# A change to a kernel

A Trainium2 kernel in raw Bass. Each change is traced through the code before it is run; then its result is given, and at the end why.

## The inputs

The reference program's inputs, by name, type and shape:

~~~text
x: float32 [64, 128, 256]
adj: float32 [64, 128, 128]
nodemask: float32 [64, 128]
L0_gnn_Wqk: float32 [256, 512]
L0_gnn_Wv: float32 [256, 256]
L0_ffn_W_gate: float32 [256, 8]
L0_ffn_b_gate: float32 [8]
L0_ffn_W_thr: float32 [256, 1]
L0_ffn_b_thr: float32 [1]
L0_ffn_W_exp: float32 [8, 256, 256]
L0_ffn_b_exp: float32 [8, 256]
L1_gnn_W1: float32 [256, 256]
L1_gnn_b1: float32 [256]
L1_gnn_W2: float32 [256, 256]
L1_gnn_b2: float32 [256]
L1_gnn_W3: float32 [256, 256]
L1_gnn_b3: float32 [256]
L1_ffn_expert_weights: float32 [2048, 2]
L1_ffn_expert_indices: int32 [2048, 2]
L1_ffn_w1: float32 [8, 256, 1024]
L1_ffn_w2: float32 [8, 1024, 256]
~~~

## The kernel

This version passes the check below. Parts that the changes do not touch are left out, as marked.

~~~python
from contextlib import ExitStack
import concourse.bass as bass
from concourse import mybir
ALU = mybir.AluOpType
ACT = mybir.ActivationFunctionType
AX = mybir.AxisListType
F32 = mybir.dt.float32
F32R = mybir.dt.float32r
I32 = mybir.dt.int32
P = 128
EPS = 1e-5
MAX_THRESHOLD = 0.25
ENGINES = 5
# ... lines 14 to 24 stand in the diff
def pairs_of_graphs(eng, body, first, last):
# ... lines 26 to 31 stand in the diff
    pe.matmul(out, lhs_hi, rhs_lo, start=False, stop=False)
    return pe.matmul(out, lhs_hi, rhs_hi, start=False, stop=last)
def build(nc, x, adj, nodemask, Wqk, Wv, W_gate, b_gate, W_thr, b_thr, W_exp, b_exp,
          W1, b1, W2, b2, W3, b3, moe_weights, moe_indices, moe_w1, moe_w2, out):
    B, N, D = x.shape
    A = Wqk.shape[1] // 2
    E = W_gate.shape[1]
    ME, _, F = moe_w1.shape
    T, TOP = moe_indices.shape
    KD = D // P
    KF = F // P
    TT = T // P
    SLOTS = 256
    HALVES = SLOTS // P
    TILES = (T * TOP + ME * (SLOTS - 1)) // SLOTS
# ... lines 47 to 53 stand in the diff
    with ctx:
        def sb(name, shape, dt=F32, stack=ctx):
            return stack.enter_context(nc.sbuf_tensor(name, shape, dt))
        sems = {}
        def sem(name):
            if name not in sems:
                sems[name] = ctx.enter_context(nc.semaphore(name))
            return sems[name]
        bank = [ctx.enter_context(nc.psum_tensor(f"bank{i}", [P, 512], F32)) for i in range(8)]
        ident = sb("ident", [P, P])
        ones = sb("ones", [P, P])
        below = sb("below", [P, P])
        zeros = sb("zeros", [P, D])
        wraw = sb("wraw", [P, 2 * KD * F])
        wsplit = sb("wsplit", [P, 4 * KD * F], F32R)
        gnn_hi = sb("gnn_hi", [P, 3 * KD * D], F32R)
        gnn_lo = sb("gnn_lo", [P, 3 * KD * D], F32R)
        NGATE = E + 2
        gate_raw = sb("gate_raw", [P, KD * NGATE])
        gate_hi = sb("gate_hi", [P, KD * NGATE], F32R)
        gate_lo = sb("gate_lo", [P, KD * NGATE], F32R)
        gate_bias = sb("gate_bias", [P, E + 1])
        bexp = sb("bexp", [E, D])
# ... lines 77 to 81 left out
        p_all = sb("p_all", [P, B])
        ri_i = sb("ri_i", [P, NG], I32)
        rw = sb("rw", [P, NG])
        ri_f = sb("ri_f", [P, NG])
        ends = [sb(f"ends{i}", [P, ME]) for i in range(2)]
        counts = sb("counts", [P, ME])
        ntiles = sb("ntiles", [P, ME])
        base = sb("base", [P, ME])
        steps_i = sb("steps_i", [P, MAXT], I32)
        steps_f = sb("steps_f", [P, MAXT])
        tiles_i = sb("tiles_i", [P, TILES], I32)
        tiles_f = sb("tiles_f", [P, TILES])
        slot_f = sb("slot_f", [P, NG])
        slot_i = sb("slot_i", [P, NG], I32)
        texp_f = sb("texp_f", [P, TILES])
        texp_i = sb("texp_i", [P, TILES], I32)
        phase1 = ExitStack()
        adjin = [sb(f"adjin{i}", [P, P], F32, phase1) for i in range(2)]
        adjTm = [sb(f"adjTm{i}", [P, P], F32, phase1) for i in range(2)]
# ... lines 101 to 106 stand in the diff
        x2b = [sb(f"x2b_{i}", [P, D]) for i in range(2)]
        xo = [sb(f"xo{i}", [P, D]) for i in range(2)]
        pv = sb("pv", [P, D])
        odd = sb("odd", [P, D])
        even = sb("even", [P, D])
        bias_sb = sb("bias_sb", [P, D])
        xin = [sb(f"xin{i}", [P, D]) for i in range(2)]
        stats = sb("stats", [P, 6])
        mv = sb("mv", [P, 2])
        veps = sb("veps", [P, 1])
        rstd = sb("rstd", [P, 1])
        statsb = sb("statsb", [P, 6])
        mvb = sb("mvb", [P, 2])
        vepsb = sb("vepsb", [P, 1])
        rstdb = sb("rstdb", [P, 1])
        minus_half = sb("minus_half", [P, 1])
        xn = [sb(f"xn{i}", [P, D]) for i in range(2)]
        wcol = [sb(f"wcol{i}", [P, 1]) for i in range(2)]
        xT_hi = [sb(f"xT_hi{i}", [P, D], F32R) for i in range(2)]
        xT_lo = [sb(f"xT_lo{i}", [P, D], F32R) for i in range(2)]
        yT_hi = sb("yT_hi", [P, D], F32R)
        yT_lo = sb("yT_lo", [P, D], F32R)
        gneg = sb("gneg", [P, E + 1])
        gmin = sb("gmin", [P, 1])
        ge = sb("ge", [P, E])
        gesum = sb("gesum", [P, 1])
        gtanh = sb("gtanh", [P, 1])
        gthr = sb("gthr", [P, 1])
        gad = sb("gad", [P, E])
        gsel = sb("gsel", [P, E])
        gsum = sb("gsum", [P, 1])
        gri = sb("gri", [P, 1])
        gw = [sb(f"gw{i}", [P, E]) for i in range(2)]
        gwT = sb("gwT", [E, P])
        adjTs = [sb(f"adjTs{i}", [P, P]) for i in range(2)]
        sup = [sb(f"sup{i}", [P, D]) for i in range(3)]
        hid = [sb(f"hid{i}", [P, D]) for i in range(2)]
        hid_hi = [sb(f"hid_hi{i}", [P, D], F32R) for i in range(2)]
        hid_lo = [sb(f"hid_lo{i}", [P, D], F32R) for i in range(2)]
        sx = sb("sx", [P, D])
        sidx = sb("sidx", [P, TOP], I32)
        wmx = sb("wmx", [B, 1])
        wneg = sb("wneg", [B, 1])
        wrow = sb("wrow", [B, P])
        wsm = sb("wsm", [B, 1])
        wrc = sb("wrc", [B, 1])
        prow = sb("prow", [B, P])
        early = ExitStack()
        v_all = sb("v_all", [P, B * D], F32, early)
        adjT_all = sb("adjT_all", [P, B * P], F32, early)
        early.close()
        late = ExitStack()
        mx = sb("mx", [P, HALVES * D], F32, late)
        mxn = sb("mxn", [P, HALVES * D], F32, late)
        mT_hi = sb("mT_hi", [P, KD * SLOTS], F32R, late)
        mT_lo = sb("mT_lo", [P, KD * SLOTS], F32R, late)
        hf = [sb(f"hf{i}", [P, 512], F32, late) for i in range(KF // 2)]
        h_hi = [sb(f"h_hi{i}", [P, KF * SLOTS], F32R, late) for i in range(2)]
        h_lo = [sb(f"h_lo{i}", [P, KF * SLOTS], F32R, late) for i in range(2)]
        my = sb("my", [P, HALVES * D], F32, late)
# ... lines 167 to 173 left out
        qkv_raw = sb("qkv_raw", [P, KD * (2 * A + D)], F32, setup)
# ... lines 175 to 177 left out
        onehot = sb("onehot", [P, ME * NG], F32, setup)
        scan = [sb(f"scan{i}", [P, ME * NG], F32, setup) for i in range(2)]
        ranks = sb("ranks", [P, ME * NG], F32, setup)
        cmp_n = sb("cmp_n", [P, ME * MAXT], F32, setup)
        cmp_t = sb("cmp_t", [P, TILES * ME], F32, setup)
# ... lines 183 to 185 left out
        HW = KD * F
# ... lines 187 to 189 left out
        oh3 = onehot[:, :].rearrange("p (e g) -> p e g", e=ME)
        sc3 = [s[:, :].rearrange("p (e g) -> p e g", e=ME) for s in scan]
        rk3 = ranks[:, :].rearrange("p (e g) -> p e g", e=ME)
        CHUNKS = 2 * HW // D
        HIGH_FROM, LOW_FROM = 6, 8
        block = ctx.enter_context(nc.Block())
        def phase_end(eng, k):
            eng.drain().then_inc(sem("phase_done"), 1)
            eng.wait_ge(sem("phase_done"), ENGINES * k)
        def steps_of_tiles(eng, step):
            last_pair = (TILES - 2) // 2 * 2
            step(Graph(1, 0, 1))
            pairs_of_graphs(eng, step, 2, last_pair)
            for n in range(last_pair, TILES):
                step(Graph(n, n // 2, n % 2))
        def has_next(g, ahead):
            return not isinstance(g.n, int) or g.n + ahead < TILES
        def own_wait(eng, *waits):
# ... lines 208 to 217 stand in the diff
            _, mean_var, veps, rs = bufs
            own_wait(pool, (sem(name + "_step"), n * 2 + 2))
            nc.gpsimd.tensor_scalar(veps[:, :], mean_var[:, 1:2], EPS, None, ALU.add).then_inc(
                sem(name + "_veps"), 1)
            pool.wait_ge(sem(name + "_veps"), n + 1)
            nc.gpsimd.tensor_tensor(rs[:, :], veps[:, :], minus_half[:, :], ALU.pow).then_inc(
                sem(name + "_rstd"), 1)
        def norm_apply(dve, src, dst, bufs, name, n):
            _, mean_var, _, rs = bufs
            dve.wait_ge(sem(name + "_rstd"), n + 1)
            nc.vector.tensor_scalar(dst, src, mean_var[:, 0:1], rs[:, 0:1], ALU.subtract, ALU.mult).then_inc(
                sem(name + "_normed"), 1)
        LNA, LNB = (stats, mv, veps, rstd), (statsb, mvb, vepsb, rstdb)
        @block.sync
        def _(sp):
            sp.dma_start(qkv_raw[:, 0:KD * 2 * A].rearrange("p (k n) -> p k n", k=KD),
                         Wqk.rearrange("(k p) n -> p k n", p=P)).then_inc(sem("qkv_in"), 16)
            sp.dma_start(qkv_raw[:, KD * 2 * A:].rearrange("p (k n) -> p k n", k=KD),
                         Wv.rearrange("(k p) n -> p k n", p=P)).then_inc(sem("qkv_in"), 16)
            sp.dma_start(mask_rows[:, :], nodemask).then_inc(sem("mask_in"), 16)
            sp.dma_start(ri_i[:, :].rearrange("p (c k) -> p c k", k=TOP),
                         moe_indices.rearrange("(c p) k -> p c k", p=P)).then_inc(sem("route_in"), 16)
            sp.dma_start(rw[:, :].rearrange("p (c k) -> p c k", k=TOP),
                         moe_weights.rearrange("(c p) k -> p c k", p=P)).then_inc(sem("route_w_in"), 16)
            for l, w in enumerate((W1, W2, W3)):
                sp.dma_start(gnn_raw[:, l * KD * D:(l + 1) * KD * D].rearrange("p (k n) -> p k n", k=KD),
                             w.rearrange("(k p) n -> p k n", p=P)).then_inc(sem("gnn_in"), 16)
            sp.wait_ge(sem("gate_zeroed"), 1)
            gr = gate_raw[:, :].rearrange("p (k n) -> p k n", k=KD)
            sp.dma_start(gr[:, :, 0:E], W_gate.rearrange("(k p) n -> p k n", p=P)).then_inc(sem("gate_in"), 16)
            sp.dma_start(gr[:, :, E:E + 1], W_thr.rearrange("(k p) n -> p k n", p=P), allow_slow_non_contiguous=True).then_inc(sem("gate_in"), 16)
            sp.dma_start(gate_bias[:, 0:E], b_gate.partition_broadcast(P)).then_inc(sem("gate_in"), 16)
            sp.dma_start(gate_bias[:, E:E + 1], b_thr.partition_broadcast(P)).then_inc(sem("gate_in"), 16)
            sp.dma_start(bexp[:, :], b_exp).then_inc(sem("bias_in"), 16)
            sp.dma_start(b3_all[:, :], b3.partition_broadcast(P)).then_inc(sem("bias_in"), 16)
            for l, b in enumerate((b1, b2)):
# ... lines 254 to 262 stand in the diff
            def load_and_zero(g):
                load1(g)
                sp.dma_start(xg[bass.ds((g.n - 2) * P, P), :], zeros[:, :]).then_inc(sem("slots_zeroed"), 16)
            for n in range(2):
                load1(Graph(n, 0, n))
            wv = wraw[:, :].rearrange("p (k e n) -> p k e n", k=KD, e=E)
            for e in range(E):
                sp.dma_start(wv[:, :, e, :], W_exp[e].rearrange("(k p) n -> p k n", p=P)).then_inc(
# ... lines 271 to 278 stand in the diff
                sp.dma_start(xin[g.par][:, :], x[bass.ds(g.n, 1)].rearrange("o p d -> (o p) d")).then_inc(
                    sem(f"x_in{g.par}"), 16)
            def store(g):
                sp.wait_ge(sem("x3_ready"), g.n + 1)
                sp.dma_start(out[bass.ds(g.n, 1)].rearrange("o p d -> (o p) d"), xo[g.par][:, :]).then_inc(
                    sem(f"x3_out{g.par}"), 16)
# ... lines 285 to 291 stand in the diff
            store(Graph(B - 5, B // 2 - 3, 1))
            store(Graph(B - 4, B // 2 - 2, 0))
            def load_rows(j):
                for h in range(HALVES):
                    wait_from(sp, sem(f"m{h}_normed"), j)
                sp.dma_start(mx[:, :].rearrange("p (h d) -> p h d", h=HALVES),
                             xg[bass.ds(j * SLOTS, SLOTS), :].rearrange("(h p) d -> p h d", p=P)).then_inc(
                    sem("rows_in"), 16)
            def load_w1(j):
                e = sp.value_load(texp_i[0:1, bass.ds(j, 1)], min_val=0, max_val=ME - 1)
                wait_from(sp, sem("w1_split"), j)
                sp.dma_start(wraw[:, 0:HW].rearrange("p (k n) -> p k n", k=KD),
                             moe_w1[bass.ds(e, 1)].rearrange("o (k p) n -> p (o k) n", p=P)).then_inc(
                    sem("w1_in"), 16)
            def load_w2(j):
                e = sp.value_load(texp_i[0:1, bass.ds(j, 1)], min_val=0, max_val=ME - 1)
                wait_from(sp, sem("w2_split"), j)
                sp.dma_start(wraw[:, HW:2 * HW].rearrange("p (k n) -> p k n", k=KF),
                             moe_w2[bass.ds(e, 1)].rearrange("o (k p) n -> p (o k) n", p=P)).then_inc(
                    sem("w2_in"), 16)
            def store_tile(j):
                sp.wait_ge(sem("y_ready"), j + 1)
                sp.dma_start(yg[bass.ds(j * SLOTS, SLOTS), :].rearrange("(h p) d -> p h d", p=P),
                             my[:, :].rearrange("p (h d) -> p h d", h=HALVES)).then_inc(sem("y_out"), 16)
            def tile_step(g):
# ... lines 317 to 321 left out
                if not (isinstance(g.n, int) and g.n == 1):
# ... lines 323 to 335 left out
            store_tile(TILES - 2)
            store_tile(TILES - 1)
            def load_x3(g):
                wait_from(sp, sem("f1"), (g.n - 1) * 2)
                sp.dma_start(fx[g.par][:, :].rearrange("p (o d) -> p o d", o=2),
                             out[bass.ds(g.n * 2, 2)].rearrange("o p d -> p o d")).then_inc(
                    sem(f"fx_in{g.par}"), 16)
            def store_sum(g):
                sp.wait_ge(sem("f2"), (g.n + 1) * 2)
                sp.dma_start(out[bass.ds(g.n * 2, 2)].rearrange("o p d -> p o d"),
                             fo[g.par][:, :].rearrange("p (o d) -> p o d", o=2)).then_inc(
                    sem(f"fo_out{g.par}"), 16)
            def pair_step(g):
                load_x3(g)
                store_sum(g.plus(-2))
# ... lines 351 to 354 left out
            sp.wait_ge(sem("y_out"), 16 * TILES)
            pairs_of_graphs(sp, pair_step, 2, TT // 2)
# ... lines 357 to 361 left out
        def _(pool):
            nc.gpsimd.memset(gate_raw[:, :], 0.0).then_inc(sem("gate_zeroed"), 1)
            nc.gpsimd.memset(minus_half[:, :], -0.5).then_inc(sem("minus_half_set"), 1)
            nc.gpsimd.memset(zeros[:, :], 0.0).then_inc(sem("zeroed"), 1)
# ... lines 366 to 375 left out
            nc.gpsimd.iota(tiles_i[:, :], pattern=[[1, TILES]], base=0, channel_multiplier=0).then_inc(
# ... lines 377 to 384 left out
            def rstd_and_weights(n):
                norm_rstd(pool, LNA, "a", n)
                c = n - LOW_FROM
                pool.wait_ge(sem("experts_hi"), c + 1)
                nc.gpsimd.tensor_tensor(wsplit[:, bass.ds(c * D + 2 * HW, D)], wraw[:, bass.ds(c * D, D)],
                                        wsplit[:, bass.ds(c * D, D)].bitcast(F32), ALU.subtract).then_inc(
                    sem("experts_split"), 1)
            pool.wait_ge(sem("minus_half_set"), 1)
            for n in range(LOW_FROM):
                norm_rstd(pool, LNA, "a", n)
            with pool.Fori(LOW_FROM, LOW_FROM + CHUNKS) as n:
                rstd_and_weights(n)
            with pool.Fori(LOW_FROM + CHUNKS, B) as n:
                norm_rstd(pool, LNA, "a", n)
            phase_end(pool, 2)
            def split_hidden(l, g):
                pool.wait_ge(sem(f"hid{l}_ready"), g.n + 1)
                wait_from(pool, sem(f"sup{l + 1}_done"), g.n)
                nc.gpsimd.tensor_tensor(hid_lo[l][:, :], hid[l][:, :], hid_hi[l][:, :].bitcast(F32),
# ... lines 404 to 410 stand in the diff
            def add_b3(g):
                pool.wait_ge(sem("combined"), g.n * 9 + 9)
                wait_from(pool, sem("x3_ready"), g.n - 1)
                nc.gpsimd.tensor_tensor(x2b[g.par][:, :], x2[g.par][:, :], b3_all[:, :], ALU.add).then_inc(
                    sem("x2b_ready"), 1)
            def step(g, a=True, nxt=True, nx2=True, b1=True, b2=True, routed=None):
                if b1:
                    add_b3(g.plus(-1))
                if nx2:
                    attend(g.plus(2))
                if b2:
                    split_hidden(1, g.plus(-2))
                if routed is not None:
                    (scatter if g.par else route)(routed)
                if b1:
                    split_hidden(0, g.plus(-1))
                if nx2:
                    norm_rstd(pool, LNA, "c", g.n + 2)
                if a:
                    norm_rstd(pool, LNB, "d", g.n)
            def route(c):
                own_wait(pool, (sem("scattered"), c * (16 * TOP)))
                pool.dma_start(sx[:, :], out[bass.ds(c, 1)].rearrange("o p d -> (o p) d")).then_inc(
                    sem("sx_in"), 16)
                nc.gpsimd.tensor_copy(sidx[:, :], slot_i[:, bass.ds(c * TOP, TOP)]).then_inc(sem("sidx_ready"), 1)
            def scatter(c):
                own_wait(pool, (sem("sx_in"), (c + 1) * 16), (sem("sidx_ready"), c + 1))
                for k in range(TOP):
                    nc.gpsimd.indirect_dma_start(
                        out=xg[:, :], out_offset=bass.IndirectOffsetOnAxis(ap=sidx[:, k:k + 1], axis=0),
# ... lines 441 to 443 left out
            norm_rstd(pool, LNA, "c", 0)
            attend(Graph(1, 0, 1))
            norm_rstd(pool, LNA, "c", 1)
            step(Graph(0, 0, 0), b1=False, b2=False)
            step(Graph(1, 0, 1), b2=False)
            pairs_of_graphs(pool, step, 2, LEAD)
            for par in range(2):
                pool.wait_ge(sem(f"x3_out{par}"), 16 * (TT // 2))
            pool.wait_ge(sem("slots_zeroed"), 16 * TILES * HALVES)
            def routed_pair(half):
                g = Graph(half * 2, half, 0)
                step(g, routed=half - LEAD // 2)
                step(g.plus(1), routed=half - LEAD // 2)
            routed_pair(LEAD // 2)
            with pool.Fori(LEAD // 2 + 1, LEAD // 2 + TT) as half:
                routed_pair(half)
            pairs_of_graphs(pool, step, LEAD + 2 * TT, B - 2)
# ... lines 461 to 463 left out
            def rstd_rows(j):
                for h in range(HALVES):
                    norm_rstd(pool, (LNA, LNB)[h], f"m{h}", j)
# ... lines 467 to 483 left out
            def gather(g):
                own_wait(pool, (sem(f"fy_in{g.par}_0"), g.half * (16 * TOP)),
                         (sem(f"fy_in{g.par}_1"), g.half * (16 * TOP)), (sem("f2"), (g.n - 1) * 2))
                nc.gpsimd.tensor_copy(fslot[g.par][:, :], slot_i[:, bass.ds(g.n * (2 * TOP), 2 * TOP)]).then_inc(
                    sem("gidx_ready"), 1)
                own_wait(pool, (sem("gidx_ready"), g.n + 1))
                for k in range(2 * TOP):
                    nc.gpsimd.indirect_dma_start(
                        out=fy[g.par][k][:, :], out_offset=None, in_=yg[:, :],
                        in_offset=bass.IndirectOffsetOnAxis(ap=fslot[g.par][:, k:k + 1], axis=0)).then_inc(
                        sem(f"fy_in{g.par}_{k // TOP}"), 16)
            own_wait(pool, (sem("y_out"), 16 * TILES))
            gather(Graph(0, 0, 0))
            gather(Graph(1, 0, 1))
            pairs_of_graphs(pool, gather, 2, TT // 2)
        @block.scalar
        def _(act):
            def copy_const(dst, src, name):
                return nc.scalar.copy(dst, src).then_inc(sem(name), 1)
# ... lines 503 to 507 left out
            copy_const(mvf[:, :, D:2 * D], qkv_raw[:, KD * 2 * A:].rearrange("p (k n) -> p k n", k=KD), "mv_kept")
# ... lines 509 to 518 left out
            def first(g):
# ... lines 520 to 522 left out
                nc.scalar.copy(adjT_all[:, bass.ds(g.n * P, P)], bank[2 + g.par][:, 0:P]).then_inc(
                    sem("adjT_kept"), 1)
                wait_from(act, sem("agg_done"), g.n - 1)
                nc.scalar.activation(adjTm[g.par][:, :], bank[2 + g.par][:, 0:P], ACT.Copy,
                                     scale=mask_all[:, bass.ds(g.n, 1)]).then_inc(sem("adjTm_ready"), 1)
            def second(g):
# ... lines 529 to 532 left out
                nc.scalar.copy(v_all[:, bass.ds(g.n * D, D)], bank[4 + g.par][:, D:2 * D]).then_inc(
                    sem("v_kept"), 1)
            def both(g):
                first(g)
                second(g.plus(-1))
            first(Graph(0, 0, 0))
            both(Graph(1, 0, 1))
            def both_and_weights(g):
                both(g)
                c = g.n - HIGH_FROM
                nc.scalar.copy(wsplit[:, bass.ds(c * D, D)], wraw[:, bass.ds(c * D, D)]).then_inc(
                    sem("experts_hi"), 1)
            pairs_of_graphs(act, both, 2, HIGH_FROM)
            act.wait_ge(sem("experts_in"), 16 * E)
            pairs_of_graphs(act, both_and_weights, HIGH_FROM, HIGH_FROM + CHUNKS)
            pairs_of_graphs(act, both, HIGH_FROM + CHUNKS, B)
# ... lines 549 to 553 left out
            def gate_exp(g):
                act.wait_ge(sem("gmin_ready"), g.n + 1)
                nc.scalar.activation(ge[:, :], gneg[:, 0:E], ACT.Exp, bias=gmin[:, 0:1], scale=-1.0,
                                     accum_out=gesum[:, :]).then_inc(sem("ge_ready"), 1)
                nc.scalar.activation(gtanh[:, :], gneg[:, E:E + 1], ACT.Tanh, scale=-0.5).then_inc(
                    sem("ge_ready"), 1)
            def scale_v(g):
                wait_from(act, sem("x1_ready"), g.n)
                nc.scalar.activation(pv[:, :], v_all[:, bass.ds(g.n * D, D)], ACT.Copy,
                                     scale=p_all[:, bass.ds(g.n, 1)]).then_inc(sem("pv_ready"), 1)
            def take_adj(g):
                wait_from(act, sem("x3_summed"), g.n - 1)
                nc.scalar.copy(adjTs[g.par][:, :], adjT_all[:, bass.ds(g.n * P, P)]).then_inc(
# ... lines 567 to 571 left out
            def keep_sup(l, g):
                act.wait_ge(sem(f"sup{l}_done"), g.n + 1)
                wait_from(act, sem("x3_summed" if l == 2 else f"agg{l}_done"), g.n)
                nc.scalar.copy(sup[l][:, :], bank[6][:, 0:D]).then_inc(sem(f"sup{l}_kept"), 1)
            def relu(l, g):
                act.wait_ge(sem(f"agg{l}_done"), g.n + 1)
                wait_from(act, sem(f"hid{l}_split"), g.n)
                wait_from(act, sem(f"sup{l + 1}_done"), g.n)
                for dst in (hid_hi[l], hid[l]):
                    for c in range(KD):
                        last = nc.scalar.activation(dst[:, c * P:(c + 1) * P], bank[7][:, c * P:(c + 1) * P],
                                                    ACT.Relu, bias=b12[:, l * KD + c:l * KD + c + 1])
                last.then_inc(sem(f"hid{l}_ready"), 1)
# ... lines 585 to 592 left out
            def keep_gwT(g):
                act.wait_ge(sem("gw_turned"), g.n + 1)
                nc.scalar.copy(gwT[:, :], bank[2][0:E, P:2 * P]).then_inc(sem("gwT_kept"), 1)
            def step(g, a=True, nxt=True, nx2=True, b1=True, b2=True):
                one, two = g.plus(-1), g.plus(-2)
# ... lines 598 to 601 left out
                if nx2:
                    scale_v(g.plus(2))
# ... lines 604 to 607 left out
                if nxt:
                    hi_a(g.plus(1))
# ... lines 610 to 615 left out
                if nxt:
                    gate_exp(g.plus(1))
# ... lines 618 to 629 left out
            pairs_of_graphs(act, step, 2, B - 2)
# ... lines 631 to 658 left out
            def tile_step(g):
                if not (isinstance(g.n, int) and g.n == 1):
# ... lines 661 to 673 left out
            keep_y(TILES - 2)
            split_w2(TILES - 1)
            keep_y(TILES - 1)
        @block.vector
        def _(dve):
# ... lines 679 to 690 left out
            for e in range(ME):
# ... lines 692 to 694 left out
            def running_sum(bufs, width):
                cur, shift = 0, 1
                while shift < width:
                    dve.wait_ge(sem("routed"), count)
                    src, dst = bufs[cur], bufs[1 - cur]
                    step_done(nc.vector.tensor_tensor(dst[..., shift:], src[..., shift:], src[..., :width - shift],
                                                      ALU.add))
                    step_done(nc.vector.tensor_copy(dst[..., :shift], src[..., :shift]))
# ... lines 703 to 705 left out
            step_done(nc.vector.tensor_copy(scan[0][:, :], bank[1][:, 0:ME * NG]))
            cur = running_sum(sc3, NG)
            step_done(nc.vector.tensor_copy(counts[:, :], sc3[cur][:, :, NG - 1]))
            dve.wait_ge(sem("routed"), step_done(nc.vector.tensor_tensor(
                ranks[:, :], scan[cur][:, :], bank[1][:, 0:ME * NG], ALU.subtract)))
            step_done(nc.vector.tensor_tensor(ranks[:, :], ranks[:, :], bank[1][:, ME * NG:2 * ME * NG], ALU.add))
            dve.wait_ge(sem("routed"), step_done(nc.vector.tensor_tensor(
                cmp_n[:, :].rearrange("p (e m) -> p e m", e=ME),
                counts[:, :].unsqueeze(2).broadcast_to([P, ME, MAXT]),
                steps_f[:, :].unsqueeze(1).broadcast_to([P, ME, MAXT]), ALU.is_gt)))
            dve.wait_ge(sem("routed"), step_done(nc.vector.tensor_reduce(
                ntiles[:, :], cmp_n[:, :].rearrange("p (e m) -> p e m", e=ME), AX.X, ALU.add)))
            step_done(nc.vector.tensor_copy(ends[0][:, :], ntiles[:, :]))
            cur = running_sum([t[:, :] for t in ends], ME)
            step_done(nc.vector.tensor_tensor(base[:, :], ends[cur][:, :], ntiles[:, :], ALU.subtract))
            dve.wait_ge(sem("routed"), step_done(nc.vector.tensor_tensor(
                cmp_t[:, :].rearrange("p (t e) -> p t e", e=ME),
                tiles_f[:, :].unsqueeze(2).broadcast_to([P, TILES, ME]),
                ends[cur][:, :].unsqueeze(1).broadcast_to([P, TILES, ME]), ALU.is_ge)))
            dve.wait_ge(sem("routed"), step_done(nc.vector.tensor_reduce(
                texp_f[:, :], cmp_t[:, :].rearrange("p (t e) -> p t e", e=ME), AX.X, ALU.add)))
            step_done(nc.vector.tensor_scalar(texp_i[:, :], texp_f[:, :], float(ME - 1), None, ALU.min))
            dve.wait_ge(sem("routed"), step_done(nc.vector.tensor_scalar(
                counts[:, :], base[:, :], float(SLOTS), None, ALU.mult)))
            for e in range(ME):
                step_done(nc.vector.scalar_tensor_tensor(
                    out=sc3[0][:, e, :], in0=rk3[:, e, :], scalar=counts[:, e:e + 1], in1=oh3[:, e, :],
                    op0=ALU.add, op1=ALU.mult))
            dve.wait_ge(sem("routed"), count)
            dve.wait_ge(sem("routed"), step_done(nc.vector.tensor_reduce(
                slot_f[:, :], scan[0][:, :].rearrange("p (e g) -> p g e", e=ME), AX.X, ALU.add)))
            step_done(nc.vector.tensor_copy(slot_i[:, :], slot_f[:, :]))
            dve.wait_ge(sem("mask_turned"), 1)
            nc.vector.tensor_copy(mask_all[:, :], bank[2][:, 0:B]).then_inc(sem("mask_ready"), 1)
            dve.wait_ge(sem("mv_hi"), 1)
# ... lines 741 to 752 stand in the diff
                nc.vector.tensor_tensor(xT_lo[g.par][:, :], bank[g.par][:, 0:D], xT_hi[g.par][:, :].bitcast(F32),
                                        ALU.subtract).then_inc(sem("a_split"), 1)
            def dot(g):
                wait_from(dve, sem("w_column"), g.n - 1)
                dve.wait_ge(sem("v_kept"), g.n + 1)
                dve.wait_ge(sem("agg_kept"), g.n + 1)
                nc.vector.tensor_tensor_reduce(out=agg_sb[g.par][:, :], in0=bank[4 + g.par][:, 0:D],
                                               in1=agg_sb[g.par][:, :], scale=1.0, scalar=0.0, op0=ALU.mult,
                                               op1=ALU.add, accum_out=wcol[g.par][:, :]).then_inc(
                    sem("w_dotted"), 1)
            def keep_column(g):
                dve.wait_ge(sem("w_dotted"), g.n + 1)
                nc.vector.tensor_copy(w_all[:, bass.ds(g.n, 1)], wcol[g.par][:, :]).then_inc(sem("w_column"), 1)
            def both(g, ahead=2):
                if not isinstance(g.n, int) or g.n >= 3:
                    keep_column(g.plus(-3))
# ... lines 769 to 777 stand in the diff
            stats_first(Graph(1, 0, 1))
            both(Graph(0, 0, 0))
# ... lines 780 to 786 stand in the diff
            dot(Graph(B - 2, B // 2 - 1, 0))
            keep_column(Graph(B - 2, B // 2 - 1, 0))
            dot(Graph(B - 1, B // 2 - 1, 1))
            keep_column(Graph(B - 1, B // 2 - 1, 1))
            dve.wait_ge(sem("w_column"), B)
            nc.vector.scalar_tensor_tensor(out=w_all[:, :], in0=w_all[:, :], scalar=INV, in1=mask_all[:, :],
                                           op0=ALU.mult, op1=ALU.mult).then_inc(sem("w_kept"), 1)
            dve.wait_ge(sem("w_turned"), 1)
            nc.vector.tensor_reduce(wmx[:, :], bank[0][0:B, 0:P], AX.X, ALU.max).then_inc(sem("wmx_ready"), 1)
            dve.wait_ge(sem("wmx_ready"), 1)
            nc.vector.tensor_scalar(wneg[:, :], wmx[:, :], -1.0, None, ALU.mult).then_inc(sem("wneg_ready"), 1)
            dve.wait_ge(sem("wexp_ready"), 1)
            nc.vector.reciprocal(wrc[:, :], wsm[:, :]).then_inc(sem("wrc_ready"), 1)
            dve.wait_ge(sem("wrc_ready"), 1)
            nc.vector.tensor_scalar(prow[:, :], wrow[:, :], wrc[:, 0:1], None, ALU.mult).then_inc(
                sem("prow_ready"), 1)
            dve.wait_ge(sem("p_turned"), 1)
            nc.vector.tensor_copy(p_all[:, :], bank[1][:, 0:B]).then_inc(sem("p_ready"), 1)
            phase_end(dve, 2)
            def stats_a(g):
                dve.wait_ge(sem("x1_ready"), g.n + 1)
                norm_stats(dve, x1[g.par][:, :], LNA, "c", g.n)
            def norm_a(g):
                wait_from(dve, sem("c_turned"), g.n)
                norm_apply(dve, x1[g.par][:, :], xn[0][:, :], LNA, "c", g.n)
# ... lines 812 to 821 left out
            def gate_start(g):
                dve.wait_ge(sem("gate_done"), g.n + 1)
                nc.vector.scalar_tensor_tensor(out=gneg[:, :], in0=bank[2][:, 0:E + 1], scalar=-1.0,
# ... lines 825 to 827 left out
                nc.vector.tensor_reduce(gmin[:, :], gneg[:, 0:E], AX.X, ALU.min).then_inc(sem("gmin_ready"), 1)
            def gate_end(g):
# ... lines 830 to 833 left out
                nc.vector.scalar_tensor_tensor(out=gad[:, :], in0=ge[:, :], scalar=2.0 / MAX_THRESHOLD,
                                               in1=gthr[:, 0:1].broadcast_to([P, E]), op0=ALU.mult,
# ... lines 836 to 865 left out
            def stats_b(g):
                dve.wait_ge(sem("combined"), g.n * 9 + 9)
                norm_stats(dve, x2[g.par][:, :], LNB, "d", g.n)
            def norm_b(g):
                wait_from(dve, sem("d_turned"), g.n)
                norm_apply(dve, x2[g.par][:, :], xn[1][:, :], LNB, "d", g.n)
            def finish(g):
                dve.wait_ge(sem("x3_summed"), g.n + 1)
                dve.wait_ge(sem("x2b_ready"), g.n + 1)
                wait_from(dve, sem(f"x3_out{g.par}"), g.half * 16)
                nc.vector.tensor_tensor(xo[g.par][:, :], bank[7][:, 0:D], x2b[g.par][:, :], ALU.add).then_inc(
                    sem("x3_ready"), 1)
            def step(g, a=True, nxt=True, nx2=True, b1=True, b2=True):
                one, two, new = g.plus(-1), g.plus(-2), g.plus(1)
# ... lines 880 to 896 left out
                if nx2:
                    stats_a(g.plus(2))
# ... lines 899 to 913 left out
            pairs_of_graphs(dve, step, 2, B - 2)
            step(Graph(B - 2, B // 2 - 1, 0), nx2=False)
            step(Graph(B - 1, B // 2 - 1, 1), nxt=False, nx2=False)
            def norm_rows(j):
                dve.wait_ge(sem("rows_in"), (j + 1) * 16)
                for h in range(HALVES):
                    norm_stats(dve, mx[:, h * D:(h + 1) * D], (LNA, LNB)[h], f"m{h}", j)
                wait_from(dve, sem("m_turned"), j)
                for h in range(HALVES):
                    norm_apply(dve, mx[:, h * D:(h + 1) * D], mxn[:, h * D:(h + 1) * D], (LNA, LNB)[h], f"m{h}", j)
# ... lines 924 to 930 left out
            def low_w1(j):
                for k in range(KD):
                    dve.wait_ge(sem("w1_hi"), j * 2 + (k + 1))
                    last = nc.vector.tensor_tensor(m1l[:, k, :], wraw[:, k * F:(k + 1) * F],
                                                   m1h[:, k, :].bitcast(F32), ALU.subtract)
                last.then_inc(sem("w1_split"), 1)
            def low_w2(j):
                for q in range(2):
                    dve.wait_ge(sem("w2_hi"), j * 2 + (q + 1))
                    lo = 3 * HW + q * HW // 2
                    last = nc.vector.tensor_tensor(wsplit[:, lo:lo + HW // 2],
                                                   wraw[:, HW + q * HW // 2:HW + (q + 1) * HW // 2],
                                                   wsplit[:, lo - HW:lo - HW // 2].bitcast(F32), ALU.subtract)
                last.then_inc(sem("w2_split"), 1)
# ... lines 945 to 967 left out
            low_w2(TILES - 1)
            def add(g):
                dve.wait_ge(sem(f"fx_in{g.par}"), (g.half + 1) * 16)
                for t in range(2):
                    dve.wait_ge(sem(f"fy_in{g.par}_{t}"), 16 * TOP * (g.half + 1))
                    wait_from(dve, sem("f2"), (g.n - 1) * 2)
                    d = slice(t * D, (t + 1) * D)
                    nc.vector.scalar_tensor_tensor(out=facc[g.par][:, d], in0=fy[g.par][t * TOP][:, :],
                                                   scalar=rw[:, bass.ds((g.n * 2 + t) * TOP, 1)],
                                                   in1=fx[g.par][:, d], op0=ALU.mult, op1=ALU.add).then_inc(
                        sem("f1"), 1)
                for t in range(2):
                    dve.wait_ge(sem("f1"), g.n * 2 + (t + 1))
                    wait_from(dve, sem(f"fo_out{g.par}"), g.half * 16)
                    d = slice(t * D, (t + 1) * D)
                    nc.vector.scalar_tensor_tensor(out=fo[g.par][:, d], in0=fy[g.par][t * TOP + 1][:, :],
                                                   scalar=rw[:, bass.ds((g.n * 2 + t) * TOP + 1, 1)],
# ... lines 985 to 989 left out
            pairs_of_graphs(dve, add, 2, TT // 2)
        @block.tensor
        def _(pe):
            pe.wait_ge(sem("onehot"), ME)
            pe.wait_ge(sem("below_set"), 1)
            nc.tensor.matmul(bank[1][:, 0:ME * NG], ones[:, :], onehot[:, :], start=True, stop=True)
            nc.tensor.matmul(bank[1][:, ME * NG:2 * ME * NG], below[:, :], onehot[:, :], start=True,
# ... lines 997 to 1002 left out
            for c in range(2):
                for a in range(KD):
                    for k in range(KD):
                        src = qkv_raw[:, k * 2 * A + c * A + a * P:k * 2 * A + c * A + (a + 1) * P]
                        last = nc.tensor.transpose(bank[3 + c][:, a * D + k * P:a * D + (k + 1) * P], src,
                                                   ident[:, :])
                last.then_inc(sem("qk_turned"), 1)
            pe.wait_ge(sem("qkT_kept"), 2)
            for k in range(KD):
                for a in range(KD):
                    last = nc.tensor.matmul(bank[5][:, k * D:(k + 1) * D],
# ... lines 1014 to 1016 left out
            last.then_inc(sem("m_done"), 1)
            phase_end(pe, 1)
            def turn(g):
                pe.wait_ge(sem("a_normed"), g.n + 1)
                wait_from(pe, sem("a_split"), g.n - 1)
                for k in range(KD):
                    nc.tensor.transpose(bank[g.par][:, k * P:(k + 1) * P], xn[g.par][:, k * P:(k + 1) * P],
                                        ident[:, :])
                pe.wait_ge(sem(f"adj_in{g.par}"), (g.half + 1) * 16)
# ... lines 1026 to 1028 left out
            def products(g):
                pe.wait_ge(sem("adjTm_ready"), g.n + 1)
                wait_from(pe, sem("agg_kept"), g.n - 1)
                nc.tensor.matmul(bank[6 + g.par][:, 0:D], adjTm[g.par][:, :], xn[g.par][:, :], start=True,
# ... lines 1033 to 1035 left out
                for k in range(KD):
                    s = slice(k * P, (k + 1) * P)
                    last = split_product(nc.tensor, bank[4 + g.par][:, :],
                                         (xT_hi[g.par][:, s], xT_lo[g.par][:, s]), (mvh[:, k, :], mvl[:, k, :]),
                                         k == 0, k == KD - 1)
                last.then_inc(sem("qv_done"), 1)
            def both(g):
                turn(g)
                products(g.plus(-1))
            turn(Graph(0, 0, 0))
            both(Graph(1, 0, 1))
            pairs_of_graphs(pe, both, 2, B)
# ... lines 1048 to 1053 left out
            def turn_a(g):
                pe.wait_ge(sem("c_normed"), g.n + 1)
                wait_from(pe, sem("c_split"), g.n)
                for k in range(KD):
                    last = nc.tensor.transpose(bank[0][:, k * P:(k + 1) * P], xn[0][:, k * P:(k + 1) * P],
                                               ident[:, :])
                last.then_inc(sem("c_turned"), 1)
            def turn_b(g):
                pe.wait_ge(sem("d_normed"), g.n + 1)
                wait_from(pe, sem("d_split"), g.n)
                for k in range(KD):
                    last = nc.tensor.transpose(bank[1][:, k * P:(k + 1) * P], xn[1][:, k * P:(k + 1) * P],
                                               ident[:, :])
                last.then_inc(sem("d_turned"), 1)
            def gate(g):
                pe.wait_ge(sem("c_split"), g.n + 1)
                wait_from(pe, sem("bias_kept"), g.n)
                for k in range(KD):
                    s, w = slice(k * P, (k + 1) * P), slice(k * NGATE, (k + 1) * NGATE)
                    last = split_product(nc.tensor, bank[2][:, 0:NGATE],
                                         (xT_hi[g.par][:, s], xT_lo[g.par][:, s]),
                                         (gate_hi[:, w], gate_lo[:, w]), k == 0, k == KD - 1)
                last.then_inc(sem("gate_done"), 1)
            def experts(g, c, k):
# ... lines 1078 to 1081 left out
                last = split_product(nc.tensor, bank[EXPERT_BANK[c]][:, :], (xT_hi[g.par][:, s], xT_lo[g.par][:, s]),
                                     (exh[:, k, c * 512:(c + 1) * 512], exl[:, k, c * 512:(c + 1) * 512]),
                                     k == 0, k == KD - 1)
                if k == KD - 1:
                    last.then_inc(sem("experts_done"), 1)
            def turn_gw(g):
                pe.wait_ge(sem("gw_ready"), g.n + 1)
                nc.tensor.transpose(bank[2][0:E, P:2 * P], gw[g.par][:, :], ident[:, :]).then_inc(sem("gw_turned"), 1)
# ... lines 1090 to 1093 left out
            def support(l, g):
                pe.wait_ge(sem("d_split" if l == 0 else f"hid{l - 1}_split"), g.n + 1)
                if l == 1:
                    wait_from(pe, sem("sup2_kept"), g.n)
                elif l == 0:
                    wait_from(pe, sem("sup1_kept"), g.n)
                else:
                    nxt = g.n + 2
                    pe.wait_ge(sem("sup0_kept"), min(nxt, B) if isinstance(nxt, int) else nxt)
                hi, lo = (yT_hi, yT_lo) if l == 0 else (hid_hi[l - 1], hid_lo[l - 1])
                for k in range(KD):
                    s = slice(k * P, (k + 1) * P)
                    last = split_product(nc.tensor, bank[6][:, 0:D], (hi[:, s], lo[:, s]),
                                         (gnh[:, l, k, :], gnl[:, l, k, :]), k == 0, k == KD - 1)
                last.then_inc(sem(f"sup{l}_done"), 1)
            def aggregate(l, g):
                pe.wait_ge(sem(f"sup{l}_kept"), g.n + 1)
# ... lines 1111 to 1116 left out
                for c in range(KD):
                    last = nc.tensor.matmul(bank[7][:, c * P:(c + 1) * P], sup[l][:, c * P:(c + 1) * P],
                                            adjTs[g.par][:, :], start=True, stop=True)
                last.then_inc(sem(f"agg{l}_done"), 1)
            def last_sum(g):
                pe.wait_ge(sem("sup2_kept"), g.n + 1)
                after = g.n + 2
                pe.wait_ge(sem("hid0_ready"), after if not isinstance(after, int) else min(after, B))
                nc.tensor.matmul(bank[7][:, 0:D], adjTs[g.par][:, :], sup[2][:, :], start=True,
                                 stop=True).then_inc(sem("x3_summed"), 1)
            def step(g, a=True, nxt=True, b1=True, b2=True):
                one, two, new = g.plus(-1), g.plus(-2), g.plus(1)
# ... lines 1129 to 1168 left out
            pairs_of_graphs(pe, step, 2, B - 2)
# ... lines 1170 to 1172 left out
            def turn_tile(j):
                for h in range(HALVES):
                    pe.wait_ge(sem(f"m{h}_normed"), j + 1)
                wait_from(pe, sem("m_split"), j)
                for k in range(KD):
                    for h in range(HALVES):
                        last = nc.tensor.transpose(bank[0][:, k * SLOTS + h * P:k * SLOTS + (h + 1) * P],
                                                   mxn[:, h * D + k * P:h * D + (k + 1) * P], ident[:, :])
                last.then_inc(sem("m_turned"), 1)
            def layer1(j):
                pe.wait_ge(sem("m_split"), j + 1)
                pe.wait_ge(sem("w1_split"), j + 1)
                for q in range(KF // 2):
                    wait_from(pe, sem("gelu"), (j - 1) * 4 + (q + 1))
                    for m in (2 * q, 2 * q + 1):
                        for k in range(KD):
                            f, s = slice(m * P, (m + 1) * P), slice(k * SLOTS, (k + 1) * SLOTS)
                            last = split_product(nc.tensor, bank[2 + q][:, (m % 2) * SLOTS:(m % 2 + 1) * SLOTS],
                                                 (m1h[:, k, f], m1l[:, k, f]), (mT_hi[:, s], mT_lo[:, s]),
                                                 k == 0, k == KD - 1)
                    last.then_inc(sem("layer1_done"), 1)
            def layer2(g):
# ... lines 1195 to 1197 left out
                for h in range(HALVES):
                    for m in range(KF):
# ... lines 1200 to 1202 left out
                        last = split_product(nc.tensor, bank[1][:, h * D:(h + 1) * D], (h_hi[g.par][:, s], h_lo[g.par][:, s]),
                                             (m2h[:, m, :], m2l[:, m, :]), m == 0, m == KF - 1)
                last.then_inc(sem("layer2_done"), 1)
            def tile_step(g):
# ... lines 1207 to 1209 left out
                layer2(g.plus(-1))
# ... lines 1211 to 1219 left out
            layer2(Graph(TILES - 1, (TILES - 1) // 2, (TILES - 1) % 2))
# ... lines 1221 to 1240 left out
~~~

## The check

Each version is built for the chip and then run in the instruction-level simulator with its race detector on. The run must end, and the outputs must be finite and agree with the reference within bounds. A version can fail by a data race, a semaphore race, a deadlock, NaN or inf, wrong values, a read of memory that it has not written, or a refusal by the build. The simulator fills memory that was never written with NaN and refuses most reads of bytes that still belong to an earlier tile.

## Change 1, to the kernel above

~~~diff
--- before.py
+++ after.py
@@ -14,11 +14,15 @@
 TINY = 1e-38
 EXPERT_BANK = (3, 4, 5, 4)
 class Graph:
-    def __init__(self, n, half, par):
+    def __init__(self, n, half, par, quarter=None, slot=None):
         self.n, self.half, self.par = n, half, par
+        self.quarter, self.slot = (n // 4, n % 4) if isinstance(n, int) else (quarter, slot)
     def plus(self, k):
         total = self.par + k
-        return Graph(self.n + k, self.half + total // 2, total % 2)
+        if self.slot is None:
+            return Graph(self.n + k, self.half + total // 2, total % 2)
+        of_four = self.slot + k
+        return Graph(self.n + k, self.half + total // 2, total % 2, self.quarter + of_four // 4, of_four % 4)
 def wait_from(eng, sem, value):
     if not (isinstance(value, int) and value <= 0):
         eng.wait_ge(sem, value)
@@ -26,6 +30,10 @@
     with eng.Fori(first // 2, last // 2) as half:
         for par in range(2):
             body(Graph(half * 2 + par, half, par))
+def fours_of_graphs(eng, body, first, last):
+    with eng.Fori(first // 4, last // 4) as quarter:
+        for slot in range(4):
+            body(Graph(quarter * 4 + slot, quarter * 2 + slot // 2, slot % 2, quarter, slot))
 def split_product(pe, out, lhs, rhs, first, last):
     (lhs_hi, lhs_lo), (rhs_hi, rhs_lo) = lhs, rhs
     pe.matmul(out, lhs_lo, rhs_hi, start=first, stop=False)
@@ -47,7 +55,7 @@
     NG = TT * TOP
     MAXT = T * TOP // SLOTS
     INV = 1.0 / float(A) ** 0.5
-    assert N == P and D == A == 2 * P and E == ME == 8
+    assert TILES * HALVES % 4 == 2 and B % 4 == 0 and N == P and D == A == 2 * P and E == ME == 8
     xg = nc.dram_tensor("routed_x", [TILES * SLOTS, D], F32)
     yg = nc.dram_tensor("routed_y", [TILES * SLOTS, D], F32)
     ctx = ExitStack()
@@ -101,6 +109,7 @@
         agg_sb = [sb(f"agg_sb{i}", [P, D], F32, phase1) for i in range(2)]
         mv_hi = sb("mv_hi", [P, KD * 2 * D], F32R, phase1)
         mv_lo = sb("mv_lo", [P, KD * 2 * D], F32R, phase1)
+        xa = [sb(f"xa{i}", [P, D], F32, phase1) for i in range(4)]
         phase1.close()
         x1 = [sb(f"x1_{i}", [P, D]) for i in range(2)]
         x2 = [sb(f"x2_{i}", [P, D]) for i in range(2)]
@@ -208,10 +217,12 @@
             for s, v in waits:
                 wait_from(eng, s, v)
             eng.sem_inc(sem("passed"), 1)
-        def norm_stats(dve, src, bufs, name, n):
+        def norm_stats(dve, src, bufs, name, n, between=None):
             st, mean_var, _, _ = bufs
             step = sem(name + "_step")
             nc.vector.bn_stats(st[:, :], src).then_inc(step, 1)
+            if between is not None:
+                between()
             own_wait(dve, (step, n * 2 + 1))
             nc.vector.bn_aggr(mean_var[:, :], st[:, :]).then_inc(step, 1)
         def norm_rstd(pool, bufs, name, n):
@@ -254,9 +265,9 @@
                 sp.dma_start(b12[:, l * KD:(l + 1) * KD], b.rearrange("(k p) -> p k", p=P), allow_slow_non_contiguous=True).then_inc(
                     sem("bias_in"), 16)
             def load1(g):
-                wait_from(sp, sem("a_normed"), g.n - 1)
-                sp.dma_start(xin[g.par][:, :], x[bass.ds(g.n, 1)].rearrange("o p d -> (o p) d")).then_inc(
-                    sem(f"x_in{g.par}"), 16)
+                wait_from(sp, sem("a_normed"), g.n - 3)
+                sp.dma_start(xa[g.slot][:, :], x[bass.ds(g.n, 1)].rearrange("o p d -> (o p) d")).then_inc(
+                    sem(f"a_in{g.slot}"), 16)
                 wait_from(sp, sem("a_turned"), g.n - 1)
                 sp.dma_start(adjin[g.par][:, :], adj[bass.ds(g.n, 1)].rearrange("o p d -> (o p) d")).then_inc(
                     sem(f"adj_in{g.par}"), 16)
@@ -271,8 +282,13 @@
                     sem("experts_in"), 16)
             phase_end(sp, 1)
             sp.wait_ge(sem("zeroed"), 1)
-            pairs_of_graphs(sp, load_and_zero, 2, 2 + TILES * HALVES)
-            pairs_of_graphs(sp, load1, 2 + TILES * HALVES, B)
+            zeroed_by = 2 + TILES * HALVES
+            for n in range(2, 4):
+                load_and_zero(Graph(n, n // 2, n % 2))
+            fours_of_graphs(sp, load_and_zero, 4, zeroed_by)
+            fours_of_graphs(sp, load1, zeroed_by, B)
+            for n in range(2):
+                sp.dma_start(xin[n][:, :], x[n]).then_inc(sem(f"x_in{n}"), 16)
             phase_end(sp, 2)
             def load2(g):
                 wait_from(sp, sem("x1_ready"), g.n - 1)
@@ -285,7 +301,7 @@
             def step(g):
                 load2(g.plus(3))
                 store(g.plus(-2))
-            for n in range(5):
+            for n in range(2, 5):
                 load2(Graph(n, n // 2, n % 2))
             pairs_of_graphs(sp, step, 2, B - 4)
             step(Graph(B - 4, B // 2 - 2, 0))
@@ -404,7 +420,7 @@
                                         ALU.subtract).then_inc(sem(f"hid{l}_split"), 1)
             def attend(g):
                 pool.wait_ge(sem("pv_ready"), g.n + 1)
-                pool.wait_ge(sem(f"x_in{g.par}"), (g.half + 1) * 16 + 16 * (B // 2))
+                pool.wait_ge(sem(f"x_in{g.par}"), (g.half + 1) * 16)
                 wait_from(pool, sem("combined"), (g.n - 2) * 9 + 1)
                 nc.gpsimd.tensor_tensor(x1[g.par][:, :], pv[:, :], xin[g.par][:, :], ALU.add).then_inc(
                     sem("x1_ready"), 1)
@@ -741,12 +757,12 @@
             nc.vector.tensor_tensor(mv_lo[:, :], mv_f[:, :], mv_hi[:, :].bitcast(F32),
                                     ALU.subtract).then_inc(sem("mv_split"), 1)
             phase_end(dve, 1)
-            def stats_first(g):
-                dve.wait_ge(sem(f"x_in{g.par}"), (g.half + 1) * 16)
-                norm_stats(dve, xin[g.par][:, :], LNA, "a", g.n)
+            def stats_first(g, between=None):
+                dve.wait_ge(sem(f"a_in{g.slot}"), (g.quarter + 1) * 16)
+                norm_stats(dve, xa[g.slot][:, :], LNA, "a", g.n, between)
             def norm_first(g):
                 wait_from(dve, sem("agg_done"), g.n - 1)
-                norm_apply(dve, xin[g.par][:, :], xn[g.par][:, :], LNA, "a", g.n)
+                norm_apply(dve, xa[g.slot][:, :], xn[g.par][:, :], LNA, "a", g.n)
             def low_first(g):
                 dve.wait_ge(sem("a_hi"), g.n + 1)
                 wait_from(dve, sem("qv_done"), g.n - 1)
@@ -769,9 +785,10 @@
                 low_first(g)
                 if ahead >= 1:
                     norm_first(g.plus(1))
+                has_dot = not isinstance(g.n, int) or g.n >= 2
                 if ahead >= 2:
-                    stats_first(g.plus(2))
-                if not isinstance(g.n, int) or g.n >= 2:
+                    stats_first(g.plus(2), (lambda: dot(g.plus(-2))) if has_dot else None)
+                elif has_dot:
                     dot(g.plus(-2))
             stats_first(Graph(0, 0, 0))
             norm_first(Graph(0, 0, 0))
@@ -780,7 +797,9 @@
             both(Graph(1, 0, 1))
             both(Graph(2, 1, 0))
             both(Graph(3, 1, 1))
-            pairs_of_graphs(dve, both, 4, B - 2)
+            fours_of_graphs(dve, both, 4, B - 4)
+            both(Graph(B - 4, B // 2 - 2, 0))
+            both(Graph(B - 3, B // 2 - 2, 1))
             both(Graph(B - 2, B // 2 - 1, 0), ahead=1)
             both(Graph(B - 1, B // 2 - 1, 1), ahead=0)
             keep_column(Graph(B - 3, B // 2 - 2, 1))
~~~

### Trace

1. Hunks in order.
 - `Graph` gains `quarter`, `slot`; `plus` carries them.
 - `fours_of_graphs` is a Fori over quarters with four slots.
 - The assert adds `TILES * HALVES % 4 == 2` and `B % 4 == 0`.
 - `xa[0..3]`, each [P, D] F32, joins the `phase1` stack just before `phase1.close()`.
 - `norm_stats` gets a `between` callback between bn_stats and bn_aggr.
 - `load1` fills `xa[g.slot]`, increments `a_in{slot}`, waits `a_normed` at n-3.
 - The sync phase 2 loops run by fours, then prefetch `x[0]`, `x[1]` into `xin`.
 - `load2` starts at 2.
 - `attend` drops the `16 * (B // 2)` offset.
 - `stats_first` and `norm_first` read `xa[g.slot]`.
 - `both` on vector puts `dot` inside the stats.
 - The vector loop runs 4..B-4 by fours, with B-4 and B-3 peeled.

2. Graph arithmetic. Inside Fori, slot 3 plus(2): of_four 5 gives quarter+1, slot 1; par 1+2=3 gives half+1, par 1. The number is 4q+5, so slot 1 and par 1 agree. Slot 0 plus(-2): -2 // 4 = -1 and -2 % 4 = 2, hence quarter-1, slot 2. This is correct. Integer n takes n // 4 and n % 4 directly. `pairs_of_graphs` leaves slot None, and the users of slot (`load1`, `stats_first`, `norm_first`) are reached on the printed lines only from fours or integer graphs.

3. Loop coverage. Sync loads 0 and 1 before phase end 1, then 2 and 3 peeled, then 4..zeroed_by, then zeroed_by..B. With TILES*HALVES = 4m+2, zeroed_by = 4m+4, divisible by four. The zero stores cover rows for n-2 = 0..TILES*HALVES-1, so `slots_zeroed` still reaches 16*TILES*HALVES. Vector: both(0..3), 4..B-5, B-4, B-3, B-2, B-1. No graph is missed.

4. Is the reuse of one xa slot guarded? Load n=4 writes xa[0] and waits `a_normed` >= 1, which norm_first(0) gives. That norm waits for the rstd, which follows bn_stats of graph 0, so both readers are finished. Load n=B-1 waits B-4, meaning graph B-5, the former owner of slot 3, is normalised. `a_in{slot}` waits (quarter+1)*16: the second DMA on a slot cannot start before the first was consumed, so one semaphore never has two DMAs in flight. Closed by `wait_from(sp, sem("a_normed"), g.n - 3)`.

5. `x_in`. Phase 2 of the old kernel had B//2 loads per parity; these now use `a_in`. Prefetch of x[0] gives x_in0 = 16, and attend(0) waits (0+1)*16. load2(2) gives 32 after `x1_ready` >= 1, and attend(2) waits 32. load2(4) waits `x1_ready` >= 3. The counts agree.

6. Can `dot` between bn_stats and bn_aggr deadlock? both(4) runs keep_column(1), low_first(4), norm_first(5), bn_stats(6), dot(2). dot(2) waits `w_column` >= 1, already issued by keep_column(1) to give 2, and `v_kept`, `agg_kept` >= 3, which need graph 2's products. Those hang on graph 3 at most through `both` on tensor and scalar, normalised earlier. bn_aggr(6) is wanted only by the pool rstd of 6. No cycle. `dot` touches agg_sb and wcol, not stats.

7. Where does `xa` lie? The stack is closed right after it, so later `sb` calls take those addresses. Does everything allocated over it stay idle until phase 2 ends? With D = 256 and KD = 2, the per-partition bytes of the old phase1 are: adjin 2*512 = 1024, adjTm 1024, agg_sb 2*1024 = 2048, mv_hi 2*2*256*4 = 4096, mv_lo 4096. The sum is 12288. After the close come x1 2048, x2 2048, x2b 2048, xo 2048, pv 1024, odd 1024, even 1024, bias_sb 1024: sum 12288. The next tensor, `xin`, began exactly where phase1 ended. `xin`, `stats`, `mv`, `minus_half` and `xn` were used during that phase, and were therefore clear of phase1.

8. With xa, phase1 runs from 0 to 16384. xa[0] is 12288..13312, xa[1] ..14336, xa[2] ..15360, xa[3] ..16384. After the close, xin[0] is 12288..13312 and xin[1] ..14336. From 14336 follow stats (24 bytes), mv, veps, rstd, statsb, mvb, vepsb, rstdb, minus_half, each a few bytes, a few hundred with padding, then xn[0] of 1024 and xn[1].
 So xa[2] lies over stats, mv, veps, rstd, minus_half and the first part of xn[0]; xa[3] lies over the rest of xn[0] and part of xn[1].

9. xin against xa[0] and xa[1]: the prefetch comes after load1(B-1), which waited `a_turned` >= B-2. If that counts one per turned graph (its increment is left out), graphs B-4 and B-3 are already normalised and slots 0 and 1 are dead. This pair may hold.

10. xa[2] against the statistics. After phase end 1 sync runs load_and_zero(2): `wait_from(sp, ..., -1)` emits nothing, so the DMA into xa[2] waits only for the phase barrier and `zeroed`. At the same time vector runs stats_first(0): bn_stats writes `stats`, bn_aggr writes `mv`; pool writes `veps`, `rstd` and reads `minus_half`; norm_first(0) writes xn[0]. No semaphore orders any of these with that DMA. The DMA also overwrites the -0.5 that pool memset once, so the pow would use elements of x as exponent. load_and_zero(3) into xa[3] likewise meets norm_first(0)'s write of xn[0], with no wait.

11. Does some wait rescue it? The consumer's wait on `a_in2` comes in both(0), after stats_first(0), norm_first(0) and stats_first(1), and orders only what vector issues later. Nothing orders the earlier writes of `stats` before the DMA. Alignment padding cannot separate them, since xin ends at the byte where xa[2] starts, and the small tensors together are less than 1024 bytes.

12. Space: the extra 4096 bytes lie under bytes allocated later anyway, so the peak does not grow and the build has no cause there. Operands stay F32 SBUF on the same engines.

13. Weighing. Counts, loops and slot reuse hold. The placement of xa[2] and xa[3] over live phase 2 scratch is certain, given that closing the stack frees the addresses, which early/late also rely on. On a chip wrong values or NaN could follow from the destroyed `minus_half`, but in the check the unordered DMA against bn_stats, bn_aggr or the pool's read comes first, at the start of phase 2. The forecast is a data race.

Verdict before the run: it fails with a data race (chance of passing: 6 in 100).

### Result

The version failed with a data race.

~~~text
RaceCondition: Single-core race (core 0)
WRITE(stats) without proper synchronization with prior op WRITE(xa2) that updates a_in2 to 16, but this WRITE only waited on a_in2 >= 0. The prior op is SDMA packets on HWDGE queue of SP (qSPDynamicHW) engines 0,1,2,3,4,5,6,7,8,9,10,11,12,13,14,15 (#28 on engine 0).
Prior Instruction I-84 :  SP DMACopy wait:S[zeroed]>=1 out=[dt.float32@xa2_set:[[256, 128], [1, 256]]] in=[dt.float32@in_x_dram_set+65536:[[256, 128], [1, 256]]] queue=qSPDynamicHW mode=Copy oob_is_err=True cce_op=AluOpType.bypass single_packet=False ant_dge_precooked=True  update:S[a_in2]+=16
Current Instruction I-2458 : DVE BNStats wait:S[a_in0]>=16 out=[dt.float32@stats_set:[[6, 128], [1, 6]]] in=[dt.float32@xa0_set:[[256, 128], [1, 256]]]  update:S[a_step]++1
~~~

## Trying a fix

Step 10 found it: the DMA I-84 into `xa2`, which updates `a_in2` to 16, meets BNStats I-2458 writing `stats`, which waited only on `a_in2` >= 0. The 4096 bytes of `xa` need tensors above them that phase 2 never uses; `hid` and `hid_hi` total exactly that.

~~~diff
--- before.py
+++ after.py
@@ -120,4 +120,6 @@
         even = sb("even", [P, D])
         bias_sb = sb("bias_sb", [P, D])
+        hid = [sb(f"hid{i}", [P, D]) for i in range(2)]
+        hid_hi = [sb(f"hid_hi{i}", [P, D], F32R) for i in range(2)]
         xin = [sb(f"xin{i}", [P, D]) for i in range(2)]
         stats = sb("stats", [P, 6])
@@ -150,6 +152,4 @@
         adjTs = [sb(f"adjTs{i}", [P, P]) for i in range(2)]
         sup = [sb(f"sup{i}", [P, D]) for i in range(3)]
-        hid = [sb(f"hid{i}", [P, D]) for i in range(2)]
-        hid_hi = [sb(f"hid_hi{i}", [P, D], F32R) for i in range(2)]
         hid_lo = [sb(f"hid_lo{i}", [P, D], F32R) for i in range(2)]
         sx = sb("sx", [P, D])
~~~

The tensors after `phase1.close()` now fill 16384 bytes before `xin`, so `xin`, `stats`, `minus_half` and `xn` lie clear of all four `xa` buffers. On the printed lines `hid` and `hid_hi` are used only after phase end 2. The order alone changes, so the space total stays the same. The remaining risk is a fault hidden behind the first, in the slot counts, the `xin` prefetch or the moved `dot`; their waits recount correctly. Chance of passing: 90 in 100.

The patched version passed the check.

The run confirms the new placement together with the slot counts, the `xin` prefetch and the moved `dot`; none of these was tested alone, and the patched version was not run on a chip. The patch cures the overlap by layout: it adds no wait and gives up no part of the change. That nothing else uses `hid` and `hid_hi` in phase 2 rests on the printed lines. No other printed place needs mending.

## Why change 1 failed

The rule comes from the layout in the code: tensors allocated after `phase1.close()` take its addresses in turn, so each whose bytes fall on a phase 1 tensor must be kept idle, by waits or a barrier, while that tensor is live. Before the change an exact fit of 12288 bytes, `x1` through `bias_sb`, protected `xin` and the statistics.

A chip would likely be harmed too (not run). The bytes are really shared, and by the same layout the DMA overwrites `minus_half`, set once by memset before the barrier.

The trace in hindsight. The forecast was right. Step 8 decided it by adding up bytes past `phase1.close()`, and steps 10 and 11 found no wait between the DMA into `xa[2]` and graph 0's statistics. One sentence of step 10 is false: the DMA of `load_and_zero(3)` into `xa[3]` does not meet `norm_first(0)`'s write of `xn[0]` with no wait. The sync engine first passes the wait for `a_turned` >= 1 in `load1` of graph 2, and by that name (its increment is left out) graph 0 is then normalised and turned. What `xa[3]` can still meet includes the read of `xn[0]` in `products` of graph 0, `norm_first(1)`'s write of `xn[1]` and `norm_first(2)`'s write of `xn[0]`. The verdict does not rest on that sentence. Two smaller slips change nothing in the verdict: in step 5, one of the B//2 old loads per parity was issued before phase end 1, and in step 6, the result of `bn_aggr(6)` is also read by `norm_first(6)`, which takes the mean from `mv`. Step 6 rests on left-out lines for how `agg_kept` and `v_kept` are reached and does not say so. Step 9 rests on the unseen increment of `a_turned` and does say so. The patched version shows that the slot counts, the prefetch and the moved `dot` pass the check together. The further overlaps named, of `veps`, `rstd`, `minus_half` and `xn`, are not reported by the message; the moved `hid` and `hid_hi` remove them as well.

To carry over. When a tensor is added to a stack whose space is reused after closing, add up the bytes and see which later-allocated tensors now fall under it. Each of those must be idle while the new tensor is live, kept so by a wait or a barrier, and none may hold a value from before, such as the -0.5 in `minus_half`, that is still needed once the new tensor is written.
